# A change to a kernel

A Trainium2 kernel in raw Bass. Each change is traced through the code before it is run; then its result is given, and at the end why.

## The inputs

The reference program's inputs, by name, type and shape:

~~~text
x: float32 [4, 1024, 256]
ctx_1024: float32 [4, 77, 256]
mask_BxS2_ik1: int32 [4, 77]
g_xattn: float32 [2]
g_ffn: float32 [2]
L0_ffn_gate_w: float32 [8, 256]
L0_ffn_gate_b: float32 [8]
L0_ffn_w1: float32 [8, 256, 256]
L0_ffn_b1: float32 [8, 256]
L0_ffn_w3: float32 [8, 256, 256]
L0_ffn_b3: float32 [8, 256]
L0_ffn_w2: float32 [8, 256, 256]
L0_ffn_b2: float32 [8, 256]
L0_ffn_ws1: float32 [512, 256]
L0_ffn_bs1: float32 [512]
L0_ffn_ws3: float32 [512, 256]
L0_ffn_bs3: float32 [512]
L0_ffn_ws2: float32 [256, 512]
L0_ffn_bs2: float32 [256]
L1_xattn_Wq: float32 [256, 16]
L1_xattn_bq: float32 [16]
L1_xattn_Wk: float32 [256, 16]
L1_xattn_bk: float32 [16]
L1_xattn_Wv: float32 [256, 16]
L1_xattn_bv: float32 [16]
L1_xattn_Wo: float32 [256, 256]
L1_xattn_bo: float32 [256]
L1_ffn_w_gate: int32 [768, 256]
L1_ffn_w_up: int32 [768, 256]
L1_ffn_w_down: int32 [256, 768]
~~~

## The kernel

This version passes the check below. Parts that the changes do not touch are left out, as marked.

~~~python
from contextlib import ExitStack
import concourse.bass as bass
from concourse import mybir
B, S, D, KV = 4, 1024, 256, 77
NE, F = 8, 256
SF, LF = 512, 768
DH, NH = 16, 16
P = 128
KD = D // P
T = B * S
GT = 4
NG = T // (P * GT)
# ... lines 13 to 20 left out
P2 = 2 * P
# ... lines 22 to 26 left out
NL = HALVED // GB
EPS = 1e-5
NEG = -1e30
# ... lines 30 to 35 stand in the diff
F32 = mybir.dt.float32
F32R = mybir.dt.float32r
BF16 = mybir.dt.bfloat16
F16 = mybir.dt.float16
I32 = mybir.dt.int32
U32 = mybir.dt.uint32
def flamingo_kernel(nc, i, out):
    ctx = ExitStack()
    with ctx:
        sems = {}
        def sem(name):
            if name not in sems:
                sems[name] = ctx.enter_context(nc.semaphore(name))
            return sems[name]
        start = (nc.sbuf_base + 31) // 32 * 32
        class Area:
            def __init__(self, at, end):
                self.at, self.end = at, end
            def put(self, name, shape, dt):
                n = 1
                for s in shape[1:]:
                    n *= s
                size = (n * (2 if dt in (BF16, F16) else 4) + 31) // 32 * 32
                t = nc.alloc_sbuf_tensor_at(name, shape, dt, offset=self.at).ap()
                self.at += size
                assert self.at <= self.end, (name, self.at, self.end)
                return t
            def put_turned(self, name, shape):
                at = self.at
                plain = self.put(name, shape, F32)
                return plain, Area(at, self.at).put(f"{name}r", shape, F32R)
        top = nc.sbuf_usable_end // 32 * 32
        keep = Area(start, top)
# ... lines 69 to 84 left out
        halfpow = keep.put("halfpow", [P, 8], F32)
        row_of = keep.put("row_of", [3, 3], F32)
        expert_no = keep.put("expert_no", [P, NE], F32)
        expert_row = keep.put("expert_row", [P, NE], F32)
        tile_no = keep.put("tile_no", [NE, NP], F32)
# ... lines 90 to 96 stand in the diff
        cnt_i = keep.put("cnt_i", [NE, 3], I32)
        cnt_f = keep.put("cnt_f", [NE, 2], F32)
        pairs_to = keep.put("pairs_to", [NE, 2], F32)
# ... lines 100 to 108 left out
        padpos = keep.put("padpos", [1, NE], I32)
        rank_base = keep.put("rank_base", [P, NE], BF16)
        pos_all = keep.put("pos_all", [P, NG, 2, GT], F32)
        expert_all = keep.put("expert_all", [P, NG, 2, GT], F32)
        out_row = keep.put("out_row", [P, NG, 2, GT], U32)
        row_shift = keep.put("row_shift", [P, NE], F32)
# ... lines 115 to 125 stand in the diff
        area_s = wa.at
        wsh = wa.put("wsh", [P, 6, 512], F32R)
        wsl = wa.put("wsl", [P, 6, 512], F32R)
        area_b = wa.at
        w1 = Area(area_b, top)
        xin, xinr = zip(*(w1.put_turned(f"xin{p}", [P, GT, D]) for p in range(2)))
        ctxC = w1.put("ctxC", [P, KD, B, KV], F32)
        mean_of = w1.put("mean_of", [P, P], F32)
# ... lines 134 to 170 left out
        w0 = Area(area_b2, top)
# ... lines 172 to 176 left out
        maski = w0.put("maski", [1, B * KV], I32)
        ints = w0.put("ints", [P, P], I32)
        gains_raw = w0.put("gains_raw", [P, 4], F32)
        assert w0.at <= w1.at
        cb = Area(area_b, area_b2)
        b13 = cb.put("b13", [P, NE, 2 * F], F32)
        b2 = cb.put("b2", [P, NE, D], F32)
        c2 = Area(area_b2, top)
        wint = c2.put("wint", [P, 9, 512], F16)
        m4Th = [c2.put(f"m4Th{c}", [P, KD, GT * P], F16) for c in range(GB)]
        m4Tl = [c2.put(f"m4Tl{c}", [P, KD, GT * P], F16) for c in range(GB)]
        cx = Area(area_x, area_y)
        yg = [cx.put(f"yg{p}", [P, 2, D], F32) for p in range(3)]
# ... lines 190 to 197 stand in the diff
        area_c = c2.at
        c2.at = area_c + 8192
        area_e = c2.at
        lnT = [[c2.put(f"lnT0{q}", [P, KD, GT * P], F32R) for q in "hl"]]
        c1 = Area(area_c, area_e)
# ... lines 203 to 205 left out
        w13_size, w2_size = KD * 2 * F * 4, KD * D * 4
        ck = Area(area_a + 6 * w13_size, area_a + NE * w13_size)
# ... lines 208 to 216 left out
        ck2 = Area(area_a + 2 * NE * w13_size + 6 * w2_size, area_a + 2 * NE * w13_size + NE * w2_size)
        wo = ck2.put("wo", [P, KD, D], F32)
        b13r = ck2.put("b13r", [NE, 2 * F], F32)
# ... lines 220 to 254 left out
        bank = ctx.enter_context(nc.psum_tensor("bank", [P, 8, 512], F32))
        xs = nc.dram_tensor("rows_by_expert", [ROWS, D], F32, kind="Internal").ap()
        ys = nc.dram_tensor("expert_out", [NT * P, D], F32, kind="Internal").ap()
        xmid = nc.dram_tensor("x_shared", [T, D], F32, kind="Internal").ap()
# ... lines 259 to 263 left out
        late_rows = nc.dram_tensor("late_rows", [NL, 2, P, KD * GT * P], F32, kind="Internal").ap()
# ... lines 265 to 283 left out
            b = 6 if f == NG else full_pair(f, 2)
            return bank[:, b + h, :].rearrange("p (j d) -> p j d", j=2)
        def last_pair(n, m):
# ... lines 287 to 292 stand in the diff
            return KINDS[u] == "P"
        def tile_slot(u):
            n = KINDS[:u].count(KINDS[u])
            return n if pair(u) else NP + n
# ... lines 297 to 311 left out
        def _(sp):
            def small(dst, src, name="small_in"):
                sp.dma_start(dst, src).then_inc(sem(name), 16)
# ... lines 315 to 318 left out
            def load_expert(e):
                c = e % 3
                sp.wait_ge(sem(f"low_done{c}"), e // 3 + 2)
                src = i["wexp"][bass.ds(e * (3 * P) + 2 * P, P), :]
                sp.dma_start(stage[c], src).then_inc(sem(f"stage_in{c}"), 16)
# ... lines 324 to 327 left out
            def store_late(f):
# ... lines 329 to 331 left out
                for q, part in enumerate((n2Th, n2Tl)):
                    dst = late_rows[f // GB, q].rearrange("p (k n) -> p k n", k=KD)[:, :, here]
                    sp.dma_start(dst, part[:, :, half].bitcast(F32)).then_inc(sem("n2T_out"), 16)
# ... lines 335 to 348 left out
            small(maski, i["mask"].rearrange("b s -> (b s)").unsqueeze(0), "mask_in")
# ... lines 350 to 357 left out
            for dst, src in ((wk.rearrange("p k j -> p (k j)"), "wk"), (wv.rearrange("p k j -> p (k j)"), "wv"),
                             (wqT, "wqT"), (wo.rearrange("p k j -> p (k j)"), "wo"), (bqk, "bqk"), (bvr, "bv")):
                small(dst, i[src], "l1_in")
            small(b13r, i["b13"], "l1_in")
# ... lines 362 to 364 left out
            def step(g, p, load=True):
                if g - 1 < HALVED:
                    store_late(g - 1)
                if g + 1 < NG:
# ... lines 369 to 374 stand in the diff
            load_expert(1)
            step(1, 1)
            sp.wait_ge(sem("filled"), 3)
            small(vo0[96:97, :, :], i["bo"].unsqueeze(1).broadcast_to([1, B, D]), "bo_in")
            for g in range(2, NG):
                step(g, g % 2, load=(g + 2 < NG))
                if g < 6:
                    spare = xs[SPARE + (g - 2) * 2 * P:SPARE + (g - 1) * 2 * P, :].rearrange("(a p) d -> p a d", p=P)
                    small(spare, zeros.unsqueeze(1).broadcast_to([P, 2, D]), "spare_out")
                if g == 5:
                    sp.wait_ge(sem("setup_copied"), 7)
# ... lines 386 to 391 left out
            for e in range(NE):
                row = sp.value_load(padpos[0:1, e:e + 1], min_val=0, max_val=SPARE - P)
                sp.dma_start(xs[bass.ds(row, P), :], zeros).then_inc(sem("pad_out"), 16)
            def rows_of_unit(t, u, which):
                n, at = P2 if pair(u) else P, tile_slot(u)
# ... lines 397 to 402 left out
            def load_tile(u):
                src = rows_of_unit(xs, u, 0)
                if u >= 4:
                    sp.wait_ge(sem("tx_done"), u - 3)
                sp.dma_start(tile_of(xg[u % 4], u), src).then_inc(sem(f"tile_in{u % 4}"), 16)
            def load_weights(u):
                at, c = tile_slot(u), u % 3
                e = sp.value_load(tile_expert[0:1, at:at + 1], min_val=0, max_val=NE - 1)
                src = i["wexp"][bass.ds(e * (3 * P), 2 * P), :].rearrange("(k p) n -> p k n", k=KD)
                if u >= 3:
                    sp.wait_ge(sem("low_done0"), EARLY[0] + u - 2)
                sp.dma_start(wraw[c], src).then_inc(sem(f"stage_in{c}"), 16)
            def store_tile(u):
                dst = rows_of_unit(ys, u, 1)
                sp.wait_ge(sem("y_sum_done"), u + 1)
                sp.dma_start(dst, tile_of(yg[u % 3], u)).then_inc(sem(f"tile_out{u % 3}"), 16)
            sp.wait_ge(sem("l1_out"), 64)
            sp.wait_ge(sem("table_done"), 1)
            load_weights(0)
            sp.wait_ge(sem("table_done"), 3)
# ... lines 423 to 465 left out
            def load_a(b):
                if b >= 3:
                    sp.wait_ge(sem("out_done"), 4 * (b - 2))
                src = xmid[b * S:(b + 1) * S, :].rearrange("(c p j) d -> p c j d", c=GB, p=P)
                sp.dma_start(xa[b % 3], src).then_inc(sem(f"xa_in{b % 2}"), 16)
# ... lines 471 to 494 left out
        def _(pool):
            def chained(ins):
                pool_count[0] += 1
                ins.then_inc(sem("pool_const"), 1)
                pool.wait_ge(sem("pool_const"), pool_count[0])
# ... lines 500 to 519 left out
            def rstd_first(g):
# ... lines 521 to 523 left out
                pool.tensor_scalar(ve[0], mv[0][:, :, 1], EPS, None, ALU.add).then_inc(sem("var0"), 1)
# ... lines 525 to 528 left out
                pool.tensor_tensor(rstd1[g % 2], ve[0], halfpow[:, 0:GT], ALU.pow).then_inc(sem("rstd0"), 1)
            def rstd_second(g):
# ... lines 531 to 533 left out
                pool.tensor_tensor(rstd2, ve[1], halfpow[:, 0:GT], ALU.pow).then_inc(sem("rstd1"), 1)
# ... lines 535 to 537 left out
            def rstd_half(h):
                n = slice(2 * h, 2 * h + 2)
                pool.wait_ge(sem("var1"), 2 * h + 1)
                pool.tensor_tensor(rstd2[:, n], ve[1][:, n], halfpow[:, n], ALU.pow).then_inc(sem("rstd1"), 1)
# ... lines 542 to 544 left out
            def shared_low(c, n):
                pool.wait_ge(sem(f"high_done{c % 3}"), n)
                pool.tensor_tensor(wsl[:, c, :], stage[c % 3], wsh[:, c, :], ALU.subtract).then_inc(sem(f"low_done{c % 3}"), 1)
            def scatter(f, p, ks=(0, 1), tiles=range(GT)):
                pool.wait_ge(sem("pos_done"), f + 1)
                for k in ks:
                    for j in tiles:
                        pool.indirect_dma_start(
                            out=xs, out_offset=bass.IndirectOffsetOnAxis(ap=pos[p][:, k, j:j + 1], axis=0),
                            in_=n2[p][:, j, :], in_offset=None).then_inc(sem(f"scattered{p}"), 16)
            def step(g, p, more=True):
# ... lines 556 to 558 left out
                scatter(f, 1 - p, (0,), first)
                scatter(f, 1 - p, (0,), second)
                if more:
# ... lines 562 to 567 stand in the diff
            rstd_half(0)
            rstd_first(1)
            shared_low(4, 2)
# ... lines 571 to 637 left out
            def rstd3(which, u, used):
# ... lines 639 to 641 left out
                pool.tensor_scalar(ve3[which][:, r_], mv3[which][:, r_, 1], EPS, scaled, ALU.add, ALU.mult).then_inc(sem(f"var{which}"), 1)
# ... lines 643 to 710 left out
            rstd3(0, 6, "n3_done")
            rstd3(0, 7, "n3_done")
            rstd3(1, 6, "n4_done")
# ... lines 714 to 721 stand in the diff
            def expert_high(g):
                if g >= 6:
                    act.wait_ge(sem("setup_copied"), 8)
                    act.wait_ge(sem("l1_out"), 64)
                stage_high(g % 3, w2h[:, g, :], g // 3 + 3)
            def ln2_apply(g, p, tiles=range(GT)):
# ... lines 728 to 730 left out
                for j in tiles:
                    act.activation(n2[p][:, j, :], x1[p][:, j, :], ACT.Identity, bias=nb2[:, j:j + 1],
                                   scale=rstd2[:, j:j + 1]).then_inc(sem("n2_done"), 1)
            def t1_copy(g, banks=(4, 5), ks=range(KD)):
                act.wait_ge(sem("s_done"), halves(g - 1))
                for k in ks:
                    act.wait_ge(sem("t1_done"), KD * g + k + 1)
                    copy(n1T[:, k, :], bank[:, banks[k], :]).then_inc(sem("n1T_done"), 1)
            def t1_copy_half(h):
                act.wait_ge(sem("t1_done"), h + 1)
                copy(n1T[:, :, 2 * h * P:(2 * h + 2) * P], bank[:, 4 + h, :].rearrange("p (k n) -> p k n", k=KD))\
                    .then_inc(sem("n1T_done"), 1)
            def softmax(g, tiles=range(GT)):
# ... lines 744 to 746 left out
                for j in tiles:
                    act.activation(probs[:, j, :], bank[:, 6, j * P:j * P + KV], ACT.Exp, bias=negmax[:, j:j + 1],
                                   scale=rstd1[g % 2][:, j:j + 1], accum_out=psums[:, j:j + 1]).then_inc(sem("probs_done"), 1)
            def softmax_half(h):
                act.wait_ge(sem("negmax_done"), 2 * h + 2)
                for j in range(2 * h, 2 * h + 2):
                    act.activation(probs[:, j, :], bank[:, 6 - 4 * h, (j % 2) * P:(j % 2) * P + KV], ACT.Exp,
                                   bias=negmax[:, j:j + 1], scale=rstd1[0][:, j:j + 1],
                                   accum_out=psums[:, j:j + 1]).then_inc(sem("probs_done"), 1)
            def pt_copy(g):
                act.wait_ge(sem("pv_done"), GT * g)
                act.wait_ge(sem("pt_done"), halves(g))
                copy(probsT, bank[0:KV, 7, :]).then_inc(sem("probsT_done"), 1)
            def pt_copy_half(h):
                act.wait_ge(sem("pt_done"), h + 1)
                copy(probsT[:, 2 * h * P:(2 * h + 2) * P], bank[0:KV, 2 if h else 7, 0:2 * P]).then_inc(sem("probsT_done"), 1)
# ... lines 763 to 769 left out
            def hidden_high(f, m):
# ... lines 771 to 774 left out
                copy(hh[:, m, n], sil[m % 2][:, n]).then_inc(sem("hh_done"), 1)
            def t2_copy(g, ks=range(KD)):
                act.wait_ge(sem("t2_done"), halves(g))
                act.wait_ge(sem("n2T_out"), 32 * min(g, HALVED))
                for k in ks:
                    copy(n2Th[:, k, :], bank[:, 4 + k, :]).then_inc(sem("n2Th_done"), 1)
# ... lines 781 to 784 left out
            def logit_copy(f):
# ... lines 786 to 788 left out
                copy(logitT, bank[0:2 * NE, 7, :]).then_inc(sem("logitT_done"), 1)
# ... lines 790 to 792 left out
            def keys_copy():
                act.wait_ge(sem("setup_mm"), 1)
                act.activation(kT.rearrange("j b s -> j (b s)"), bank[0:DH, 2, 0:B * KV], ACT.Identity, bias=bqk[:, 1:2])\
                    .then_inc(sem("setup_copied"), 1)
                act.activation(vT.rearrange("j b s -> j (b s)"), bank[:, 7, 0:B * KV], ACT.Identity, bias=bvr)\
                    .then_inc(sem("setup_copied"), 1)
            def queries_copy():
                act.wait_ge(sem("setup_mm"), 2)
                for m in range(KD):
                    copy(kq0[:, m, :, :].rearrange("p b s -> p (b s)"), bank[:, piece_bank(2, m), 0:B * KV])\
                        .then_inc(sem("setup_copied"), 1)
                copy(kb0, bank[0:KV, piece_bank(2, 1), 400:400 + B]).then_inc(sem("setup_copied"), 1)
            def outs_copy(h):
                act.wait_ge(sem("setup_mm"), 3 + h)
                act.wait_ge(sem("filled"), 3)
                copy(vo0[0:KV, 2 * h:2 * h + 2, :].rearrange("p b d -> p (b d)"), bank[0:KV, piece_bank(3 + h, 0), :])\
# ... lines 809 to 815 stand in the diff
                silu(f, 0)
                if g > 1:
                    pt_copy(g)
# ... lines 819 to 842 left out
                t2_copy(g, (1,))
                if nxt:
                    softmax(g + 1, first)
# ... lines 846 to 851 stand in the diff
                             (bs13.rearrange("p a m -> p (a m)"), i["bs13"]), (bs2f, i["bs2"].partition_broadcast(3))):
                act.dma_start(dst, src).then_inc(sem("small_in"), 16)
            t1_copy_half(0)
# ... lines 855 to 871 left out
            ln2_apply(0, 0, range(2, GT))
            pt_copy(1)
            t2_copy_half(1)
# ... lines 875 to 885 stand in the diff
            silu(f, 1)
            hidden_high(f, 1)
            silu(f, 2)
            hidden_high(f, 2)
# ... lines 890 to 910 stand in the diff
                    act.wait_ge(sem("hb_done"), tile_slot(u) - NP + 1)
                    act.activation(hb[u % 2][:, 0:F], hb[u % 2][:, 0:F], ACT.Silu).then_inc(sem("silu2_done"), 1)
            def high_of(u):
                if u >= 2:
# ... lines 915 to 921 stand in the diff
            def out_copy(u):
                n = D * (2 if pair(u) else 1)
# ... lines 924 to 926 left out
                copy(yg[u % 3].rearrange("p j d -> p (j d)")[:, 0:n], bank[:, 6 + u % 2, 0:n]).then_inc(sem("y_done"), 1)
            act.wait_ge(sem("table_done"), 3)
# ... lines 929 to 944 left out
            def norm(which, u, src, dst, done, tiles):
                act.wait_ge(sem(f"shift{which}"), which * (NG + 1) + u + 1)
                for j in tiles:
                    m = u % GB * GT + j
                    act.activation(dst[:, j, :], src[:, j, :], ACT.Identity, bias=nb3[which][:, m:m + 1],
                                   scale=rs3[which][:, m:m + 1]).then_inc(sem(done), 1)
# ... lines 951 to 958 left out
            def copy_n3(u, ks=range(KD)):
                if u >= GB:
                    act.wait_ge(sem("s3_done"), u - 1)
                for k in ks:
                    act.wait_ge(sem("t3_done"), KD * u + k + 1)
                    copy(n3T[:, k, u % GB, :], bank[:, 4 + 2 * (u % GB) + k, :]).then_inc(sem("n3T_done"), 1)
            def softmax3(b):
# ... lines 966 to 970 left out
                for c in range(GB):
                    act.activation(attnT[0:KV, c, :], bank[0:KV, 4 + c, :], ACT.Exp, scale=0.25, bias=sbias[:, 1:2],
                                   accum_out=ssum2[:, c:c + 1]).then_inc(sem("attn_done"), 1)
            def copy_n4(u, ks=range(KD)):
# ... lines 975 to 979 left out
                for k in ks:
                    copy(m4Th[u % GB][:, k, :], bank[:, 6 - 2 * (u % GB) + k, :]).then_inc(sem("n4Th_done"), 1)
            def silu3(b, c, m):
# ... lines 983 to 988 left out
                act.activation(sl3[n % 3], bank[:, last_pair(b * GB + c, m), :], ACT.Silu, scale=DEQ / ROW_SCALE).then_inc(sem("sl3_done"), 1)
            def high3(b, c, m):
# ... lines 991 to 996 left out
                copy(g3h[:, m, :], sl3[n % 3]).then_inc(sem("g3h_done"), 1)
# ... lines 998 to 1003 left out
            def late_high(v, m):
# ... lines 1005 to 1007 left out
                copy(lhh[:, m, :], lsil[m % 2]).then_inc(sem("hh_done"), 1)
# ... lines 1009 to 1114 left out
        def _(pe):
# ... lines 1116 to 1146 left out
                    pe.wait_ge(sem("setup_copied"), 2)
# ... lines 1148 to 1150 left out
            def values(g, b, tiles=range(GT)):
                pe.wait_ge(sem("probsT_done"), halves(g))
                pe.wait_ge(sem("n2Tl_done"), KD * g if g > 1 else 1)
                for j in tiles:
                    mm(bank[:, 4 + j // 2, (j % 2) * D:(j % 2 + 1) * D], probsT[:, j * P:(j + 1) * P],
                       ctxr[:, bass.ds(b, 1), :].rearrange("s a d -> s (a d)"), start=True, stop=True).then_inc(sem("pv_done"), 1)
# ... lines 1157 to 1185 left out
            def up(f, m, between=None):
# ... lines 1187 to 1191 left out
                if m == 2 and f <= 5:
                    pe.wait_ge(sem("setup_copied"), (2, 2, 5, 6, 7, 8)[f])
# ... lines 1194 to 1272 left out
            def rank(f):
# ... lines 1274 to 1280 left out
                mm(o, onesb, rank_base.unsqueeze(1).broadcast_to([P, GT, NE]), start=False, stop=True).then_inc(sem("rank_done"), 1)
# ... lines 1282 to 1288 left out
            def queries():
                pe.wait_ge(sem("setup_copied"), 2)
                pe.wait_ge(sem("shared_done"), pairs(2))
                for m in range(KD):
                    mm(bank[:, piece_bank(2, m), 0:B * KV], wqT[:, m * P:(m + 1) * P], kT.rearrange("j b s -> j (b s)"), start=True, stop=True)
                for b in range(B):
                    last = mm(bank[0:KV, piece_bank(2, 1), 400 + b:401 + b], kT[:, b, :], bqk[:, 0:1], start=True, stop=True)
                last.then_inc(sem("setup_mm"), 1)
            def outs(h):
                pe.wait_ge(sem("bias_ready"), 3)
                pe.wait_ge(sem("shared_done"), pairs(3 + h))
                for b in (2 * h, 2 * h + 1):
                    o = bank[0:KV, piece_bank(3 + h, 0), (b % 2) * D:(b % 2 + 1) * D]
                    last = mm(o, vT[:, b, :], wo[:, 0, :], start=True, stop=True)
                last.then_inc(sem("setup_mm"), 1)
# ... lines 1304 to 1309 stand in the diff
            def step(g, b, bn, p, nxt=True):
                f = g - 1
                up(f, 0)
# ... lines 1313 to 1466 left out
                    pe.wait_ge(sem("xTl_done"), u - 1)
# ... lines 1468 to 1478 left out
                pe.wait_ge(sem("low_done0"), EARLY[0] + u + 1)
                pe.wait_ge(sem("xTl_done"), u + 1)
# ... lines 1481 to 1483 left out
                    pe.wait_ge(sem("hb_done"), tile_slot(u - 2) - NP + 1)
# ... lines 1485 to 1508 left out
                pe.wait_ge(sem("hTl_done"), u + 1)
# ... lines 1510 to 1518 left out
            pe.wait_ge(sem("table_done"), 3)
            experts = {0: expert_of(0)}
# ... lines 1521 to 1539 left out
                    pe.wait_ge(sem("hTl_done"), NU)
                    pe.wait_ge(sem("hb_done"), NS)
# ... lines 1542 to 1556 left out
                    pe.wait_ge(sem("xTl_done"), NU)
# ... lines 1558 to 1711 left out
        def _(dve):
            tt, ts, stt, cp = dve.tensor_tensor, dve.tensor_scalar, dve.scalar_tensor_tensor, dve.tensor_copy
            count = [0]
            def chained(ins):
                count[0] += 1
                ins.then_inc(sem("dve_const"), 1)
                dve.wait_ge(sem("dve_const"), count[0])
# ... lines 1719 to 1776 left out
            def residual_half(h):
                dve.wait_ge(sem("pscale_done"), 2 * h + 2)
                dve.wait_ge(sem("pv_done"), 2 * h + 2)
                for j in range(2 * h, 2 * h + 2):
                    stt(x1[0][:, j, :], bank[:, 4 + h, (j % 2) * D:(j % 2 + 1) * D], pscale[:, j:j + 1], xin[0][:, j, :],
                        ALU.mult, ALU.add).then_inc(sem("x1_done"), 1)
            def ln2_stats_half(h):
# ... lines 1784 to 1792 left out
                ts(ve[1][:, n], mv[1][:, n, 1], EPS, None, ALU.add).then_inc(sem("var1"), 1)
                ts(negm[:, n], mv[1][:, n, 0], -1.0, None, ALU.mult).then_inc(sem("var1"), 1)
# ... lines 1795 to 1799 left out
            def residual1(g, p, turns, tiles=range(GT)):
# ... lines 1801 to 1803 left out
                for j in tiles:
                    dve.wait_ge(sem("pv_done"), GT * g + (j // 2 + 1) * 2)
                    stt(x1[p][:, j, :], bank[:, 4 + j // 2, (j % 2) * D:(j % 2 + 1) * D], pscale[:, j:j + 1], xin[p][:, j, :],
                        ALU.mult, ALU.add).then_inc(sem("x1_done"), 1)
# ... lines 1808 to 1814 left out
            def t2_low(g, ks=range(KD)):
                for k in ks:
                    dve.wait_ge(sem("n2Th_done"), KD * g + k + 1)
                    tt(n2Tl[:, k, :], bank[:, 4 + k, :], n2Th[:, k, :], ALU.subtract).then_inc(sem("n2Tl_done"), 1)
# ... lines 1819 to 1831 left out
            def route_a(f):
                dve.wait_ge(sem("gate_done"), f + 1)
                parts = bank[:, 7, 0:2 * GT * NE].rearrange("p (j q e) -> p j q e", j=GT, q=2)
                tt(logit, parts[:, :, 1, :], gbias.unsqueeze(1).broadcast_to([P, GT, NE]), ALU.add).then_inc(sem("logit_done"), 1)
                dve.wait_ge(sem("logit_done"), 2 * f + 1)
                tt(logit, parts[:, :, 0, :], logit, ALU.add).then_inc(sem("logit_done"), 1)
# ... lines 1838 to 1843 left out
            def route_a2(f):
# ... lines 1845 to 1847 left out
                tt(dlog[:, :, NE:NE + 1], top8[:, :, 1:2], m0, ALU.subtract).then_inc(sem("dlog_done"), 1)
            def route_b(f):
                dve.wait_ge(sem("topi_done"), GT * (f + 1))
                for k in range(2):
                    tt(onehot[:, k, :, :], expert_no.unsqueeze(1).broadcast_to([P, GT, NE]),
                       top8i[:, :, k:k + 1].broadcast_to([P, GT, NE]), ALU.is_equal).then_inc(sem("onehot_done"), 1)
# ... lines 1854 to 1857 left out
                tt(routed, onehot[:, 0, :, :], onehot[:, 1, :, :], ALU.add).then_inc(sem("routed_done"), 1)
            def route_c(f):
                dve.wait_ge(sem("elog_done"), f + 1)
                dve.tensor_reduce(esum, elog[:, :, 0:NE], AX.X, ALU.add).then_inc(sem("weights_step"), 1)
                dve.wait_ge(sem("weights_step"), 4 * f + 1)
                dve.reciprocal(esum, esum).then_inc(sem("weights_step"), 1)
                dve.wait_ge(sem("weights_step"), 4 * f + 2)
                ts(gatew[:, 0, :], esum, gains[:, 2:3], None, ALU.mult).then_inc(sem("weights_step"), 1)
# ... lines 1866 to 1870 left out
            def route_d(f):
                dve.wait_ge(sem("rank_done"), f + 1)
                tt(rrow, bank[:, 7, 0:GT * NE].rearrange("p (j e) -> p j e", j=GT),
                   expert_row.unsqueeze(1).broadcast_to([P, GT, NE]), ALU.add).then_inc(sem("rrow_done"), 1)
                dve.tensor_reduce(rsum, routed.rearrange("p j e -> p e j"), AX.X, ALU.add).then_inc(sem("rsum_done"), 1)
            def route_d2(f, p, turns):
# ... lines 1877 to 1880 left out
                tt(rank_base, rank_base, rsum, ALU.add).then_inc(sem("base_done"), 1)
# ... lines 1882 to 1884 left out
                with nc.allow_low_precision(reason="sums of whole numbers below 2^24, converted at the end"):
                    dve.tensor_reduce(pos[p], rsel, AX.X, ALU.add).then_inc(sem("pos_done"), 1)
# ... lines 1887 to 1889 left out
            def step(g, p, nxt=True, more=True):
# ... lines 1891 to 1924 left out
                if g == 2:
                    dve.wait_ge(sem("l1_in"), 16 * 7)
                    tt(wo[:, 0, :], wo[:, 0, :], wo[:, 1, :], ALU.add).then_inc(sem("bias_ready"), 1)
                if g == 3:
                    chained(tt(next_less, ident[0:NE, 1:NE + 1], ident[0:NE, 0:NE], ALU.subtract))
                    chained(ts(next_less[:, NE - 1:NE], next_less[:, NE - 1:NE], -1.0, None, ALU.add))
# ... lines 1931 to 1936 stand in the diff
            chained(dve.memset(barred, 0.0))
            chained(dve.memset(row_of[:, 0:2], 0.0))
            chained(dve.memset(row_of[:, 2:3], 1.0))
# ... lines 1940 to 1943 left out
            for h in range(2):
# ... lines 1945 to 1950 left out
                if h == 0:
                    dve.wait_ge(sem("ctx_mean"), 1)
                    tt(ctxC[:, :, 0, :], ctxT[:, 0, :, :], bank[:, 6, 0:KV].unsqueeze(1).broadcast_to([P, KD, KV]), ALU.subtract)\
                        .then_inc(sem("ctx_centred"), 1)
                    dve.wait_ge(sem("mask_in"), 16)
                    ts(barred[0:1].rearrange("p b s -> p (b s)"), maski, 0.0, NEG, ALU.is_equal, ALU.mult)\
# ... lines 1957 to 1965 left out
            tt(gw[:, :, NE:2 * NE], gwf, gw[:, :, 0:NE], ALU.subtract).then_inc(sem("bias_ready"), 1)
            chained(ts(fgain, gains[:, 3:4], DEQ * DEQ / (ROW_SCALE * HID_SCALE), None, ALU.mult))
            dve.memset(rank_base, 0.0).then_inc(sem("base_done"), 1)
            def shared_bias():
# ... lines 1970 to 1975 left out
                stt(bs2[0:3, :], part[2], row_of[:, 2:3], pick, ALU.mult, ALU.add).then_inc(sem("bias_ready"), 1)
# ... lines 1977 to 1986 left out
            for k in range(KD):
                tt(ctxC[:, k, 1:B, :], ctxT[:, 1:B, k, :], bank[:, 3, 0:(B - 1) * KV].rearrange("p (b s) -> p b s", b=B - 1),
                   ALU.subtract).then_inc(sem("ctx_centred"), 1)
# ... lines 1990 to 2000 left out
            def tile_counts():
                dve.wait_ge(sem("count_mm"), 1)
                tt(padpos, bank[0:1, 7, 8:8 + NE], expert_row[0:1], ALU.add).then_inc(sem("padpos_done"), 1)
# ... lines 2004 to 2007 left out
            def tile_shift():
                dve.wait_ge(sem("tiles_done"), 1)
                ts(shift8, cnt_f[:, 0:1], -float(P), float(RC), ALU.mult, ALU.add).then_inc(sem("ge_done"), 1)
            def split_tiles():
                dve.wait_ge(sem("count_mm"), 2)
                chained(ts(pairs_to, bank[0:NE, 7, 0:2], float(NP), None, ALU.min))
                chained(ts(pair_rows, pairs_to[:, 0:1], pairs_to[:, 1:2], float(P2), ALU.subtract, ALU.mult))
                stt(rest_rows, cnt_f[:, 0:1], float(P), pair_rows, ALU.mult, ALU.subtract).then_inc(sem("tiles_done"), 1)
            def pair_steps():
                ts(ge_in[:, 0:NP], tile_no, pairs_to[:, 0:1], None, ALU.is_ge).then_inc(sem("ge_done"), 1)
                ts(pair_step, pair_rows, -1.0, float(RC), ALU.mult, ALU.add).then_inc(sem("ge_done"), 1)
                dve.wait_ge(sem("tiles_done"), 2)
                chained(tt(rest_gap, row_gap, rest_rows, ALU.subtract))
            def shift_kept():
                dve.wait_ge(sem("count_mm"), 2)
                stt(row_shift, bank[:, 6, 16:16 + NE], float(P), expert_row, ALU.mult, ALU.subtract)\
                    .then_inc(sem("row_shift_done"), 1)
            def single_steps():
                dve.wait_ge(sem("count_mm"), 3)
                cp(rest_to, bank[0:NE, 7, 40:41])
                chained(tt(rest_step[:, 0:1], bank[0:NE, 7, 41:42], rest_gap, ALU.add))
                ts(ge_in[:, NP:NU], tile_no[:, 0:NS], float(P), rest_to, ALU.mult, ALU.is_ge)
                tt(rest_step[:, 1:2], rest_step[:, 0:1], shift8, ALU.subtract).then_inc(sem("ge_done"), 1)
            def tile_tables():
                dve.wait_ge(sem("count_mm"), 4)
                ts(tile_expert, bank[0:1, 7, 64:64 + NU], float(NE - 1), None, ALU.min).then_inc(sem("table_done"), 1)
# ... lines 2034 to 2042 stand in the diff
            hidden_low(f, 0)
            split_tiles()
# ... lines 2045 to 2049 left out
            hidden(f, 2)
            hidden_low(f, 2)
            hidden(f, 3)
# ... lines 2053 to 2081 stand in the diff
                tt(hb[p][:, 0:F], hb[p][:, 0:F], hb[p][:, F:2 * F], ALU.mult).then_inc(sem("hid_done"), 1)
            def hidden_low_of(u):
# ... lines 2084 to 2090 stand in the diff
            dve.wait_ge(sem("setup_copied"), 8)
            dve.wait_ge(sem("table_done"), 3)
            rows_low(0)
# ... lines 2094 to 2113 left out
            def x2(u, ks=(0, 1), tiles=range(GT)):
# ... lines 2115 to 2120 left out
                for k in ks:
                    for j in tiles:
                        if k:
                            dve.wait_ge(sem("x2a_done"), u * GT + j + 1)
                        stt(rows_of(u)[:, j, :], yr[:, c, k, j, :], gate_all[:, u, k, j:j + 1], rows_of(u)[:, j, :],
                            ALU.mult, ALU.add).then_inc(sem("x2b_done" if k else "x2a_done"), 1)
# ... lines 2127 to 2146 left out
            def score_max(b):
# ... lines 2148 to 2155 left out
                tt(sbias[:, 0:1], smax, kbias[:, b:b + 1], ALU.add).then_inc(sem("smax_step"), 1)
                dve.wait_ge(sem("smax_step"), 5 * b + 4)
                stt(sbias[:, 1:2], kbias[:, b:b + 1], 1.0, sbias[:, 0:1], ALU.mult, ALU.subtract).then_inc(sem("smax_step"), 1)
                dve.wait_ge(sem("smax_step"), 5 * b + 5)
                ts(sbias[:, 1:2], sbias[:, 1:2], 0.25, None, ALU.mult).then_inc(sem("sbias_done"), 1)
            def scaled_values(b):
                dve.wait_ge(sem("attn_done"), GB * (b + 1))
                tt(ssum, ssum2[:, 0:1], ssum2[:, 1:2], ALU.add).then_inc(sem("vscale_step"), 1)
                dve.wait_ge(sem("vscale_step"), 3 * b + 1)
                dve.reciprocal(ssum, ssum).then_inc(sem("vscale_step"), 1)
                dve.wait_ge(sem("vscale_step"), 3 * b + 2)
                ts(vscale[0:KV, :], ssum, gains[0:KV, 1:2], None, ALU.mult).then_inc(sem("vscale_step"), 1)
# ... lines 2168 to 2170 left out
                ts(vob, vo[0:97, b, :], vscale, None, ALU.mult).then_inc(sem("vob_done"), 1)
# ... lines 2172 to 2187 left out
            def hidden3(b, c, m):
                n = (b * GB + c) * ML + m
                dve.wait_ge(sem("sl3_done"), n + 1)
                stt(sl3[n % 3], bank[:, last_pair(b * GB + c, m) + 1, :], HID_SCALE, sl3[n % 3], ALU.mult, ALU.mult).then_inc(sem("g3_done"), 1)
            def low3(b, c, m):
                n = (b * GB + c) * ML + m
                dve.wait_ge(sem("g3h_done"), n + 1)
                tt(g3l[:, m, :], sl3[n % 3], g3h[:, m, :], ALU.subtract).then_inc(sem("low3_done"), 1)
# ... lines 2196 to 2212 left out
            def late_low(v, m):
                dve.wait_ge(sem("hh_done"), MS * (NG + v) + m + 1)
                tt(lhl[:, m, :], lsil[m % 2], lhh[:, m, :], ALU.subtract).then_inc(sem("hl_done"), 1)
# ... lines 2216 to 2395 left out
def kernel(**inputs):
# ... lines 2397 to 2406 left out
    wexp = np.stack([np.stack([w13[e, :P], w13[e, P:], slices(w2[e].T)]) for e in range(NE)])
# ... lines 2408 to 2443 left out
~~~

## The check

Each version is built for the chip and then run in the instruction-level simulator with its race detector on. The run must end, and the outputs must be finite and agree with the reference within bounds. A version can fail by a data race, a semaphore race, a deadlock, NaN or inf, wrong values, a read of memory that it has not written, or a refusal by the build. The simulator fills memory that was never written with NaN and refuses most reads of bytes that still belong to an earlier tile.

## Change 1, to the kernel above

~~~diff
--- before.py
+++ after.py
@@ -30,6 +30,9 @@
 DEQ = 1.0 / 127.0
 ROW_SCALE = 2.0 ** 11
 HID_SCALE = 2.0 ** -19
+LARGEST = 2.0 ** 15 / 16
+SMALLEST = 1e-30
+EXPONENT = 0x7F800000
 ALU = mybir.AluOpType
 ACT = mybir.ActivationFunctionType
 AX = mybir.AxisListType
@@ -90,7 +93,8 @@
         base_no = keep.put("base_no", [1, NU], F32)
         next_less = keep.put("next_less", [NE, NE], F32)
         row_gap = keep.put("row_gap", [NE, 1], F32)
-        b13c = keep.put("b13c", [P, 4, NE], F32)
+        b13c = keep.put("b13c", [P, 5, NE], F32)
+        wsum = b13c[:, 4, :]
         incl = keep.put("incl", [NE, NE], F32)
         excl = keep.put("excl", [NE, NE], F32)
         zeros = keep.put("zeros", [P, D], F32)
@@ -115,11 +119,17 @@
         gate_all = keep.put("gate_all", [P, NG, 2, GT], F32)
         tile_expert = keep.put("tile_expert", [1, NU], I32)
         tile_row = keep.put("tile_row", [1, 2, NU], I32)
+        wsq = keep.put("wsq", [P, NE], F32)
+        wpow = keep.put("wpow", [P, NE], F32)
+        wscale = keep.put("wscale", [P, NE], F32)
+        unscale = keep.put("unscale", [P, NE], F32)
+        b3c = keep.put("b3c", [P, 2, NE], F32)
         area_a = keep.at
+        early = Area(area_a, top).put("early", [P, 2, KD, 2 * F], F32)
         wa = Area(area_a, top)
         wraw = [wa.put(f"wraw{p}", [P, KD, 2 * F], F32) for p in range(3)]
-        wph = [wa.put(f"wph{p}", [P, KD, 2 * F], F32R) for p in range(2)]
-        wpl = [wa.put(f"wpl{p}", [P, KD, 2 * F], F32R) for p in range(2)]
+        wph = [wa.put(f"wph{p}", [P, KD, 2 * F], F16) for p in range(2)]
+        wpl = [wa.put(f"wpl{p}", [P, KD, 2 * F], F16) for p in range(2)]
         wa.at = area_a + 2 * NE * KD * 2 * F * 4
         w2h = wa.put("w2h", [P, NE, KD * D], F32R)
         w2l = wa.put("w2l", [P, NE, KD * D], F32R)
@@ -190,8 +200,8 @@
         ct = Area(area_a + 8 * KD * 2 * F * 4, area_a + (2 * NE - 1) * KD * 2 * F * 4)
         xgr = [ct.put(f"xg{p}", [P, 2, D], F32R) for p in range(4)]
         xg = [t.bitcast(F32) for t in xgr]
-        xTh = [ct.put(f"xTh{p}", [P, KD * P2], F32R) for p in range(2)]
-        xTl = [ct.put(f"xTl{p}", [P, KD * P2], F32R) for p in range(2)]
+        xTh = [ct.put(f"xTh{p}", [P, KD * P2], F16) for p in range(2)]
+        xTl = [ct.put(f"xTl{p}", [P, KD * P2], F16) for p in range(2)]
         hb, hbr = zip(*(ct.put_turned(f"hb{p}", [P, 2 * F]) for p in range(2)))
         hTh = [ct.put(f"hTh{p}", [P, KD * P2], F32R) for p in range(2)]
         hTl = [ct.put(f"hTl{p}", [P, KD * P2], F32R) for p in range(2)]
@@ -287,6 +297,8 @@
             return 2 * ((n + m) % 2)
         def piece_bank(f, n):
             return (2 * (f % 2) + 2 + n) % 4
+        def early_of(g):
+            return range(g - 1, g) if g < 3 else range(2 * g - 4, 2 * g - 2) if g < 6 else range(0)
         def halves(g):
             return g + 2
         def pair(u):
@@ -369,6 +381,11 @@
                     load_expert(g + 1)
                 if load:
                     load_x(g + 2, p)
+                for at, e in enumerate(early_of(g)):
+                    if early_of(g)[0]:
+                        sp.wait_ge(sem("norm_step"), early_of(g)[0])
+                    src = i["wexp"][e * (3 * P):e * (3 * P) + 2 * P, :].rearrange("(k p) n -> p k n", k=KD)
+                    sp.dma_start(early[:, at], src).then_inc(sem("early_in"), 16)
                 store_mid(g - 1, 1 - p)
             load_x(2, 0)
             load_expert(0)
@@ -562,6 +579,11 @@
                     rstd_first(g + 2)
                 scatter(f, 1 - p, (1,), first)
                 scatter(f, 1 - p, (1,), second)
+                if g == 6:
+                    pool.wait_ge(sem("setup_copied"), 8)
+                    pool.tensor_scalar(wpow, wsum, SMALLEST, None, ALU.max).then_inc(sem("norm_step"), 1)
+                    pool.wait_ge(sem("norm_step"), NE + 1)
+                    pool.tensor_tensor(wpow, wpow, halfpow[:, 0:NE], ALU.pow).then_inc(sem("norm_step"), 1)
             rstd_first(0)
             shared_low(0, 1)
             shared_low(1, 1)
@@ -714,8 +736,8 @@
             rstd3(1, 7, "n4_done")
         @block.scalar
         def _(act):
-            def copy(dst, src):
-                return act.activation(dst, src, ACT.Copy)
+            def copy(dst, src, scale=1.0):
+                return act.activation(dst, src, ACT.Copy, scale=scale)
             def stage_high(c, dst, n):
                 act.wait_ge(sem(f"stage_in{c}"), 16 * n)
                 copy(dst, stage[c]).then_inc(sem(f"high_done{c}"), 1)
@@ -809,7 +831,7 @@
                     .then_inc(sem("setup_copied"), 1)
             def biases_copy():
                 act.wait_ge(sem("setup_mm"), 5)
-                copy(b13c.rearrange("p m e -> p (m e)"), bank[:, piece_bank(5, 0), 0:4 * NE]).then_inc(sem("setup_copied"), 1)
+                copy(b13c.rearrange("p m e -> p (m e)"), bank[:, piece_bank(5, 0), 0:5 * NE]).then_inc(sem("setup_copied"), 1)
             def step(g, p, nxt=True):
                 f = g - 1
                 first, second = range(2), range(2, GT)
@@ -846,6 +868,10 @@
                 if nxt:
                     softmax(g + 1, second)
                 expert_high(g)
+                for at, e in enumerate(early_of(g)):
+                    act.wait_ge(sem("early_in"), 16 * (early_of(g)[-1] + 1))
+                    w = early[:, at].rearrange("p k n -> p (k n)")
+                    act.activation(w, w, ACT.Square, accum_out=wsq[:, e:e + 1]).then_inc(sem("norm_step"), 1)
             for dst, src in ((gains_raw[:, 0:2], i["g_xattn"].partition_broadcast(P)),
                              (gains_raw[:, 2:4], i["g_ffn"].partition_broadcast(P)),
                              (gbias, i["gate_b"].partition_broadcast(P)), (gwf.rearrange("p k e -> p (k e)"), i["gate_w"]),
@@ -875,11 +901,16 @@
             for g in range(1, NG):
                 step(g, g % 2, nxt=(g + 1 < NG))
             f = NG - 1
+            experts = {}
+            def scale_of(table, e):
+                return table[:, bass.ds(e, 1)]
             def weights_high(u):
+                at = tile_slot(u)
+                experts[u] = act.value_load(tile_expert[0:1, at:at + 1], min_val=0, max_val=NE - 1)
                 act.wait_ge(sem(f"stage_in{u % 3}"), 16 * (EARLY[u % 3] + u // 3 + 1))
                 if u >= 2:
                     act.wait_ge(sem("hm_done"), u - 1)
-                copy(wph[u % 2], wraw[u % 3]).then_inc(sem("high_done0"), 1)
+                copy(wph[u % 2], wraw[u % 3], scale_of(wscale, experts[u])).then_inc(sem("high_done0"), 1)
             logit_copy(f)
             silu(f, 0)
             hidden_high(f, 0)
@@ -890,21 +921,22 @@
             silu(f, 3)
             route_exp(f)
             hidden_high(f, 3)
+            act.wait_ge(sem("table_done"), 1)
+            act.wait_ge(sem("norm_step"), NE + 4)
             weights_high(0)
             def rows_high(u):
                 n = KD * (P2 if pair(u) else P)
                 act.wait_ge(sem("tx_done"), u + 1)
-                copy(xTh[u % 2][:, 0:n], bank[:, 4 + u % 2, 0:n]).then_inc(sem("xTh_done"), 1)
+                copy(xTh[u % 2][:, 0:n], bank[:, 4 + u % 2, 0:n], ROW_SCALE).then_inc(sem("xTh_done"), 1)
             def silu_of(u):
                 if pair(u):
-                    at = tile_slot(u)
-                    e = act.value_load(tile_expert[0:1, at:at + 1], min_val=0, max_val=NE - 1)
+                    at, e = tile_slot(u), experts[u]
                     act.wait_ge(sem("ha_done"), at + 1)
                     if u >= 2:
                         act.wait_ge(sem("hTl_done"), u - 1)
                     for m in range(2):
                         n = slice(m * P2, (m + 1) * P2)
-                        act.activation(hb[u % 2][:, n], bank[:, 2 * (u % 2), n], ACT.Silu,
+                        act.activation(hb[u % 2][:, n], bank[:, 2 * (u % 2), n], ACT.Silu, scale=scale_of(unscale, e),
                                        bias=b13c[:, m:m + 1, bass.ds(e, 1)].rearrange("p m e -> p (m e)"))\
                             .then_inc(sem("silu2_done"), 1)
                 else:
@@ -915,7 +947,7 @@
                     act.wait_ge(sem("y_mm_done"), u - 1)
                 if pair(u):
                     act.wait_ge(sem("h2_done"), 2 * (tile_slot(u) + 1))
-                    copy(hTh[u % 2], hb[u % 2]).then_inc(sem("hTh_done"), 1)
+                    copy(hTh[u % 2], hb[u % 2], scale_of(unscale, experts[u])).then_inc(sem("hTh_done"), 1)
                 else:
                     act.wait_ge(sem("th_done"), tile_slot(u) - NP + 1)
                     copy(hTh[u % 2][:, 0:KD * P], bank[:, 6 + u % 2, KD * P:2 * KD * P]).then_inc(sem("hTh_done"), 1)
@@ -1304,6 +1336,8 @@
             def biases():
                 pe.wait_ge(sem("l1_in"), 16 * 7)
                 pe.wait_ge(sem("shared_done"), pairs(5))
+                pe.wait_ge(sem("norm_step"), NE)
+                mm(bank[:, piece_bank(5, 0), 4 * NE:5 * NE], mean_of, wsq, start=True, stop=True)
                 for m in range(4):
                     last = pe.transpose(bank[:, piece_bank(5, 0), m * NE:(m + 1) * NE], b13r[:, m * P:(m + 1) * P], ident[0:NE, 0:NE])
                 last.then_inc(sem("setup_mm"), 1)
@@ -1931,6 +1965,14 @@
                     chained(ts(row_gap, ident[0:NE, NE - 1:NE], float(NP * P2), float(RC), ALU.mult, ALU.add))
                     chained(ts(base_no[0:1, 0:NP], tile_no[0:1, :], float(P2), None, ALU.mult))
                     chained(ts(base_no[0:1, NP:NU], tile_no[0:1, 0:NS], float(P), None, ALU.mult))
+                if g == 7:
+                    dve.wait_ge(sem("norm_step"), NE + 2)
+                    chained(ts(wpow.bitcast(I32), wpow.bitcast(I32), EXPONENT, None, ALU.bitwise_and))
+                    chained(ts(wscale, wpow, LARGEST, None, ALU.mult))
+                    chained(ts(wpow, wscale, ROW_SCALE, None, ALU.mult))
+                    dve.reciprocal(unscale, wpow).then_inc(sem("norm_step"), 1)
+                    stt(b3c, b13c[:, 2:4, :], ROW_SCALE, wscale.unsqueeze(1).broadcast_to([P, 2, NE]), ALU.mult, ALU.mult)\
+                        .then_inc(sem("norm_step"), 1)
             chained(dve.memset(ones3, 0.0))
             chained(dve.memset(ones3[0:3, :], 1.0))
             chained(dve.memset(bs2, 0.0))
@@ -2034,9 +2076,15 @@
                 for q in range(2):
                     tt(tile_row[0:1, q, :], bank[0:1, 7, 128 + 64 * q:128 + 64 * q + NU], base_no, ALU.add)\
                         .then_inc(sem("table_done"), 1)
+            experts = {}
+            def scale_of(table, e):
+                return table[:, bass.ds(e, 1)]
             def weights_low(u):
+                at = tile_slot(u)
+                experts[u] = dve.value_load(tile_expert[0:1, at:at + 1], min_val=0, max_val=NE - 1)
                 dve.wait_ge(sem("high_done0"), EARLY[0] + u + 1)
-                tt(wpl[u % 2], wraw[u % 3], wph[u % 2], ALU.subtract).then_inc(sem("low_done0"), 1)
+                stt(wpl[u % 2], wraw[u % 3], scale_of(wscale, experts[u]), wph[u % 2], ALU.mult, ALU.subtract)\
+                    .then_inc(sem("low_done0"), 1)
             hidden(f, 0)
             tile_counts()
             tile_shift()
@@ -2053,29 +2101,31 @@
             hidden_low(f, 3)
             shift_kept()
             route_c(f)
+            dve.wait_ge(sem("table_done"), 1)
+            dve.wait_ge(sem("norm_step"), NE + 4)
             weights_low(0)
             shared_out(f, 1, (0,))
             shared_out(f, 1, (1,))
             def rows_low(u):
                 n = KD * (P2 if pair(u) else P)
                 dve.wait_ge(sem("xTh_done"), u + 1)
-                tt(xTl[u % 2][:, 0:n], bank[:, 4 + u % 2, 0:n], xTh[u % 2][:, 0:n], ALU.subtract).then_inc(sem("xTl_done"), 1)
+                stt(xTl[u % 2][:, 0:n], bank[:, 4 + u % 2, 0:n], ROW_SCALE, xTh[u % 2][:, 0:n], ALU.mult, ALU.subtract)\
+                    .then_inc(sem("xTl_done"), 1)
             def gated(u):
-                at, p = tile_slot(u), u % 2
-                e = dve.value_load(tile_expert[0:1, at:at + 1], min_val=0, max_val=NE - 1)
+                e, p = experts[u], u % 2
                 dve.wait_ge(sem("hm_done"), u + 1)
                 if pair(u):
                     for m in range(2):
                         n = slice(m * P2, (m + 1) * P2)
                         dve.wait_ge(sem("silu2_done"), silus(u) + m + 1)
                         stt(hb[p][:, n], bank[:, 2 * p + 1, n],
-                            b13c[:, 2 + m:3 + m, bass.ds(e, 1)].rearrange("p m e -> p (m e)"), hb[p][:, n], ALU.add, ALU.mult)\
+                            b3c[:, m:m + 1, bass.ds(e, 1)].rearrange("p m e -> p (m e)"), hb[p][:, n], ALU.add, ALU.mult)\
                             .then_inc(sem("h2_done"), 1)
                 else:
                     if u >= 2:
                         dve.wait_ge(sem("hTl_done"), u - 1)
-                    tt(hb[p], bank[:, 2 * p, :], b13[:, bass.ds(e, 1), :].rearrange("p a n -> p (a n)"), ALU.add)\
-                        .then_inc(sem("hb_done"), 1)
+                    stt(hb[p], bank[:, 2 * p, :], scale_of(unscale, e), b13[:, bass.ds(e, 1), :].rearrange("p a n -> p (a n)"),
+                        ALU.mult, ALU.add).then_inc(sem("hb_done"), 1)
             def gated_single(u):
                 p = u % 2
                 dve.wait_ge(sem("silu2_done"), silus(u) + 1)
@@ -2084,7 +2134,7 @@
                 p = u % 2
                 dve.wait_ge(sem("hTh_done"), u + 1)
                 if pair(u):
-                    tt(hTl[p], hb[p], hTh[p], ALU.subtract).then_inc(sem("hTl_done"), 1)
+                    stt(hTl[p], hb[p], scale_of(unscale, experts[u]), hTh[p], ALU.mult, ALU.subtract).then_inc(sem("hTl_done"), 1)
                 else:
                     tt(hTl[p][:, 0:KD * P], bank[:, 6 + p, KD * P:2 * KD * P], hTh[p][:, 0:KD * P], ALU.subtract)\
                         .then_inc(sem("hTl_done"), 1)
~~~

### Trace

Step 1. The diff in order.
- Constants LARGEST = 2048, SMALLEST, EXPONENT.
- `b13c` grows to [P, 5, NE], with `wsum` as its row 4.
- `wsq`, `wpow`, `wscale`, `unscale`, `b3c` are new in `keep`. `early` is laid at `area_a`. `wph`/`wpl` become F16.
- `xTh`/`xTl` become F16.
- `early_of(g)` is new.
- SP loads w13 of each expert into `early` (sem `early_in`, waits on `norm_step`).
- Pool at g == 6: max and pow on `wpow`.
- `copy` takes a scale; `biases_copy` copies 5*NE columns.
- Act squares `early` into `wsq`; `weights_high`, `rows_high`, `silu_of` and `high_of` scale.
- PE `biases` adds one matmul.
- DVE at g == 7 forms `wscale`, `unscale`, `b3c`; the low parts and `gated` use them.

Step 2. `early_of`, with NG = 4096/512 = 8. g=1 gives [0], g=2 [1], g=3 [2,3], g=4 [4,5], g=5 [6,7], g=6 and 7 nothing. All eight experts appear once. SP runs `step(1, 1)` and `range(2, NG)`, and Act runs `range(1, NG)`, so both meet the same lists. The index `early_of(g)[0]` is taken only inside the loop, never on an empty range.

Step 3. Could a load overwrite a slot still being squared? At g=2 slot 0 is refilled after `norm_step` >= 1, the first Square. At g=3 the wait is 2, and squares 0 and 1 are done. At g=4 it is 4, and at g=5 it is 6. Each wait covers every earlier Square. Act waits for 16, 32, 64, 96, 128 on `early_in`. At g=3 two DMAs share the semaphore, but 64 is the full total of four, so no partial mixture meets it; the skill's DMA page says only the full increment means data landed. No slot conflict is found.

Step 4. Is `norm_step` met by differing increments? Act makes 1..8. PE waits 8 in `biases`; `biases_copy` follows `setup_mm` 5 and makes `setup_copied` 8 (2+3+2+1). Pool waits that 8, then makes 9, waits 9, makes 10. DVE waits 10 and makes 11 and 12. Act and DVE wait 12. Each writer begins only after the previous writer's total, so every value has one meaning.

Step 5. Deadlock? SP in step g waits for the end of Act's step g-1. That end needs `early` of g-1, issued in SP step g-1; the n2T stores of blocks up to g-2, also made by SP step g-1; and the stage load for expert g-1, earlier still. In the other direction, Act at the end of step g needs SP step g past `load_expert(g + 1)`, whose wait `e // 3 + 2` concerns expert g-2. The inside of `load_x` is left out. The final two squares sit in Act step 5. `up(5, 2)` waits `setup_copied` 8, so `biases` belongs before it; the call itself is not printed. `up(5, ...)` is in PE step 6, after the scores Act needs in step 5. Pool's block ends its step 6 and DVE's is in step 7. No printed cycle appears.

Step 6. Memory of `early`: 2*2*512*4 = 8192 bytes at `area_a`, over `wraw0` and `wraw1`. `load_weights(0)` writes the first of those after `table_done` 1 (the later weight loads follow it on SP), which follows the last block's routing, downstream of PE's wait for eight squares. `ck` starts at `area_a` + 24576 and `ct` at + 32768, both clear of it. Left-out lines could place something else at the start of `area_a`; none is printed. `keep` grows by 4*32 + 64 + 32 = 224 bytes; the total cannot be formed.

Step 7. The PE matmul: `mean_of` [P, P] and `wsq` [P, 8], both F32, write bank piece_bank(5,0) = (2+2) % 4 = 0, columns 32..39. The transposes take columns 0..31 and nothing accumulates, so the cleared bits do no harm. MATMULs complete in program order, so `last.then_inc` covers it. Is `mean_of` still intact? It lies 8192 + 2464 bytes past `area_b`, under `b13` (16384 bytes). `b13` also covers `xin`, which is needed until block 7, after `biases`. Its load is left out, but it cannot be that early without also destroying `xin`.

Step 8. Scale arithmetic. If `mean_of` is 1/256, as its name and D suggest, `wsum` is Frobenius²/256, its root Frobenius/16. With `halfpow` = -0.5 (used for rstd) the power is 16/Frobenius, and the mask rounds it down to a power of two. Any weight then scales to at most 16*2048 = 32768, below the fp16 maximum. Normalised rows of 256 elements are at most 16 before any gain, and 16*2048 = 32768 also fits. Hi plus lo keeps about 22 bits. No overflow is seen.

Step 9. The mask operand: `wpow.bitcast(I32)` AND 0x7F800000. The skill's DVE operand page says raw-bit mode takes an immediate as a 32-bit pattern and AND is exact. As a float the number 2^31 - 2^23 is exact too. The builder's encoding of it is not shown, a small open risk. `chained` waits after each of the three writes, so the in-place `wpow` updates are ordered.

Step 10. Algebra for pairs: the bank holds S*(xw), S = 2048*wscale, `unscale` = 1/S. Silu receives unscale*bank + b. `gated` gives (bank + S*b3)*silu, since `b3c` = b13c[2:4]*2048*wscale. `hTh` and `hTl` both multiply by `unscale`. For singles, `hb` = bank*unscale + b13, and later copies stay at scale 1.0. Both branches come out unscaled, so no factor is missing.

Step 11. Reads of `tile_expert`. Act and DVE now load it in `weights_high` and `weights_low`, after `table_done` 1, and every later unit follows. Could DVE's own wait precede `tile_tables`? From the wait before `weights_low(0)` to the later wait for `table_done` 3 no call appears, so it must lie in left-out lines 2045 to 2049, before. SP's `load_weights(0)` already waited for the same value. `experts[u]` is filled before `silu_of`, `high_of` and `gated` read it, if the weights of u precede them; the matmuls themselves need those weights.

Step 12. Operand rules. `rows_low` and the single `hb` take one PSUM tensor and one SBUF tensor; the others are SBUF only, all starting at partition 0. No narrow write goes to PSUM. An ACTIVATE scale may be a [128,1] pointer, and dynamic slices already served as bias and scalar. Pool touches only SBUF. F16 matmul operands change together, so products do not mix dtypes. The entries of `experts` grow with u; PE keeps a like dictionary, though register limits are not shown.

Step 13. Weighing. Nothing printed yields a fault. The riskiest new access is the `early` refill and its alias with `wraw`, closed by `sp.wait_ge(sem("norm_step"), early_of(g)[0])` and `sp.wait_ge(sem("table_done"), 1)`. What remains is unseen allocation at `area_a` and builder handling of the mask. A pass is forecast.

Verdict before the run: it passes the check (chance of passing: 79 in 100).

### Result

The version passed the check. It also gave the right result on a Trainium2 chip.

## Why change 1 passed

A near version read memory that it had not written, or went out of bounds:

~~~text
RuntimeError: Attempt to read data for sbuf tensor wpow_i_98 (id: 55) accessed memory that's potentially conflicting with
  - wpow_97 (line 62, 
~~~

From that version to this one:

~~~diff
--- before.py
+++ after.py
@@ -122,5 +122,4 @@
         wsq = keep.put("wsq", [P, NE], F32)
         wpow = keep.put("wpow", [P, NE], F32)
-        wpow_i = Area(keep.at - NE * 4, keep.at).put("wpow_i", [P, NE], I32)
         wscale = keep.put("wscale", [P, NE], F32)
         unscale = keep.put("unscale", [P, NE], F32)
@@ -1969,5 +1968,5 @@
                 if g == 7:
                     dve.wait_ge(sem("norm_step"), NE + 2)
-                    chained(ts(wpow_i, wpow_i, EXPONENT, None, ALU.bitwise_and))
+                    chained(ts(wpow.bitcast(I32), wpow.bitcast(I32), EXPONENT, None, ALU.bitwise_and))
                     chained(ts(wscale, wpow, LARGEST, None, ALU.mult))
                     chained(ts(wpow, wscale, ROW_SCALE, None, ALU.mult))
~~~

The near version broke at the step that rounds the scale to a power of two. Pool writes `wpow` in float32 with `ALU.max` and then `ALU.pow`. DVE waits for `norm_step` at `NE + 2` = 10, then masks the same 32 bytes as integers and next reads them as float for `wscale`.

The line that keeps it right is `chained(ts(wpow.bitcast(I32), wpow.bitcast(I32), EXPONENT, None, ALU.bitwise_and))`: a view of the one tensor that Pool wrote.

The near version laid a second tensor, `wpow_i`, at `keep.at - NE * 4`, which is 8*4 = 32 bytes back and so exactly over `wpow`. Only `wpow` had been written. The message names both: reading `wpow_i_98` conflicts with `wpow_97`. The refused read is the input of the mask, the only instruction that names `wpow_i`, as both input and output. The check refuses most reads of bytes that still belong to an earlier tile, and the message applies that to this second tensor. The kernel's own `put_turned` also lays two tensors at one address; the lines that read the second of each pair are left out, so no wider rule about such pairs is drawn here. The wait was present in both versions, so it was not the cause.

That the mask itself is exact rests on the skill page about DVE operands: raw-bit mode passes bits unchanged and takes an immediate as a 32-bit pattern.

The near version has no chip run (not run). This version also gave the right result on a chip.

The trace in hindsight. Step 12 is false in one clause: after `rows_low` and the single `hb` it says "the others are SBUF only", but the pair branch of `gated` also reads `bank[:, 2 * p + 1, n]`, and on Act `rows_high`, `silu_of` and `biases_copy` read `bank` too. This does no harm, since each has only one PSUM tensor input. Step 9 came nearest to the fault: it examined "`wpow.bitcast(I32)` AND 0x7F800000" and the three `chained` waits, but asked only how the immediate is encoded, not under which tensor name the bytes are read. Step 13 ranked the `early` refill as riskiest, so the reason the near version points to was only half reached.

Recounted and right: 224 bytes of growth, 8192 bytes of `early`, `norm_step` ending at 12, bank 0 with columns 32 to 39.

Steps 5, 6, 7 and 11 lean on left-out lines (`load_x`, other users of `area_a`, the load of `b13`, the call of `tile_tables`), and step 8 on the contents of `mean_of` and `halfpow`. The result shows the version runs and agrees, the mask's immediate included; it does not settle each of those lines.

To carry over. When a change reads float bytes as integers, check that the read goes through a bitcast of the tensor that was written; a second tensor placed at the same address was refused here even though the semaphores ordered the accesses.
